# A change to a kernel

A Trainium2 kernel in raw Bass. Each change is traced through the code before it is run; then its result is given, and at the end why.

## The inputs

The reference program's inputs, by name, type and shape:

~~~text
L0_attn_x: float32 [16, 512, 128]
L0_attn_ln1_g: float32 [128]
L0_attn_ln1_b: float32 [128]
L0_attn_WQ: float32 [128, 128]
L0_attn_bQ: float32 [128]
L0_attn_WK: float32 [128, 128]
L0_attn_bK: float32 [128]
L0_attn_WV: float32 [128, 128]
L0_attn_bV: float32 [128]
L0_attn_WO: float32 [128, 128]
L0_attn_bO: float32 [128]
L0_attn_Wg: float32 [128, 128]
L0_attn_bg: float32 [128]
L0_attn_A: float32 [64]
L0_attn_Bw: float32 [128, 64]
L0_attn_Cw: float32 [64, 128]
L0_attn_ln2_g: float32 [128]
L0_attn_ln2_b: float32 [128]
L0_attn_W1: float32 [128, 512]
L0_attn_b1: float32 [512]
L0_attn_W2: float32 [512, 128]
L0_attn_b2: float32 [128]
L0_ffn_norm_weight: float32 [128]
L0_ffn_gate_weight: bfloat16 [8, 128]
L0_ffn_gate_bias: bfloat16 [8]
L0_ffn_mlp1_weight: bfloat16 [8, 256, 128]
L0_ffn_mlp1_bias: bfloat16 [8, 256]
L0_ffn_mlp2_weight: bfloat16 [8, 128, 128]
L0_ffn_mlp2_bias: bfloat16 [8, 128]
~~~

## The kernel

This version passes the check below. Parts that the changes do not touch are left out, as marked.

~~~python
from contextlib import ExitStack
import numpy as np
import concourse.bass as bass
from concourse import mybir
ALU = mybir.AluOpType
ACT = mybir.ActivationFunctionType
AX = mybir.AxisListType
F32 = mybir.dt.float32
BF16 = mybir.dt.bfloat16
B, T, D = 16, 512, 128
P = 128
NT = T // P
H, DH = 16, 8
NPAIR = H // 2
HG = 4
NG = H // HG
NCH = NG * NT
N = 64
DFF = 512
NJ = DFF // P
E, I = 8, 128
VW = 32
NPART = 3
# ... lines 24 to 33 left out
        self.sem, self.per = sem, per
def build(nc, a, out):
    with ExitStack() as ctx:
        def sb(name, shape, dt=F32):
            return ctx.enter_context(nc.sbuf_tensor(name, shape, dt))
        def signal(name, per):
            return Signal(ctx.enter_context(nc.semaphore(name)), per)
        ps = ctx.enter_context(nc.psum_tensor("ps", [P, 8, 512], F32))
        def bank(k):
# ... lines 43 to 48 stand in the diff
        identb = sb("identb", [P, P], BF16)
        mask = sb("mask", [P, 2, 2 * P], BF16)
# ... lines 51 to 53 left out
        zrow = sb("zrow", [NPART, T], BF16)
        wq, wk, wv, wo, wg = (sb(n, [P, P]) for n in ("wq", "wk", "wv", "wo", "wg"))
        bw = sb("bw", [P, P])
        cw = sb("cw", [P, P])
        ncw = sb("ncw", [P, P])
        w1 = sb("w1", [P, DFF])
        w2 = sb("w2", [P, NJ, P])
        cols = {n: sb(n, [P, 1]) for n in ("ln1_g", "ln1_b", "bQ", "bK", "ln2_g", "ln2_b")}
        b1c = sb("b1c", [P, NJ])
        acol = sb("acol", [P, 1])
        rows = {n: sb("row_" + n, [P, P]) for n in ("bV", "bg", "b2", "nw")}
        gbias_b = sb("gbias_b", [P, E], BF16)
        gbias = sb("gbias", [P, E])
        gw = sb("gw", [P, E], BF16)
        m1 = sb("m1", [P, E, 2, P], BF16)
        m2 = sb("m2", [P, E, P])
        mb_b = sb("mb_b", [P, E, 2], BF16)
        mbias = sb("mbias", [P, E, 2])
        b2st = sb("b2st", [P, P], BF16)
# ... lines 73 to 77 left out
        xn = sb("xn", [P, 2, NT, D])
        xc = sb("xc", [P, 2, NT, D], BF16)
        junk = sb("junk", [P, NT, D], BF16)
        h0 = sb("h0", [P, NT, D])
# ... lines 82 to 87 stand in the diff
        kr = sb("kr", [P, T])
        qz = [sb(f"qz{i}", [P, NPAIR, 2, T], BF16) for i in range(2)]
        kd = [sb(f"kd{i}", [P, NPAIR, T], BF16) for i in range(2)]
        va = sb("va", [P, 2, NT, H, VW])
        st = sb("st", [P, 2, T])
        gpre = sb("gpre", [P, NT, D])
        gth = sb("gth", [P, 2, NT, D])
        mx = sb("mx", [P, NT, H])
        mr = sb("mr", [P, NT, H])
        nm = sb("nm", [P, NT, NPART, H], BF16)
        nmT = sb("nmT", [NPART * H, T], BF16)
# ... lines 99 to 105 left out
        aoT = sb("aoT", [P, T])
        lg = sb("lg", [P, NT, E], BF16)
        dl = sb("dl", [P, NT, E, E])
        bt = sb("bt", [P, NT, E, E])
        rank = sb("rank", [P, NT, E])
        lmax = sb("lmax", [P, NT])
        ld = sb("ld", [P, NT, E])
        ex = sb("ex", [P, NT, E])
        exs = sb("exs", [P, NT, E])
        zs = sb("zs", [P, NT])
        zr = sb("zr", [P, NT])
        cmb = sb("cmb", [P, NT, E])
        cr = sb("cr", [P, NT, E])
        cp = sb("cp", [P, NT, P], BF16)
        cT = sb("cT", [P, 2, T], BF16)
# ... lines 121 to 127 stand in the diff
        st2 = sb("st2", [P, NT, 6])
        mv2 = sb("mv2", [P, NT, 2])
        v2t = sb("v2t", [P, NT])
        r3 = sb("r3", [P, NT])
        h2 = sb("h2", [P, NT, D])
        h2T = sb("h2T", [P, T])
        hid = sb("hid", [P, NJ, T])
        sres = sb("sres", [P, NT, D])
# ... lines 136 to 146 stand in the diff
        weights_in = signal("weights_in", 1)
        pad_in = signal("pad_in", 1)
        expert_ps = signal("expert_ps", 1)
        expert_sb = signal("expert_sb", 1)
        consts = signal("consts", 1)
        x_in = signal("x_in", 16)
        xr_in = signal("xr_in", 16)
        xn_copied = signal("xn_copied", 16)
        xc_copied = signal("xc_copied", 16)
        stacks_in = signal("stacks_in", 16 * 6)
        qk_out = signal("qk_out", 16 * 6)
# ... lines 158 to 173 stand in the diff
        k_ps = signal("k_ps", 1)
        v_ps = signal("v_ps", 1)
        u_ps = signal("u_ps", 1)
        g_ps = signal("g_ps", 1)
        qkhi_ok = signal("qkhi_ok", 2)
        qkr_ok = signal("qkr_ok", 2)
        qkmid_ok = signal("qkmid_ok", 2)
        qklo_ok = signal("qklo_ok", 2)
        v_ok = signal("v_ok", 1)
        st_ok = signal("st_ok", 1)
        gpre_ok = signal("gpre_ok", 1)
        gth_ok = signal("gth_ok", 1)
        s_ps = signal("s_ps", 2 * NCH)
# ... lines 187 to 189 left out
        nmT_ok = signal("nmT_ok", 1)
        sT_ps = signal("sT_ps", NCH)
        exp_ok = signal("exp_ok", NCH)
# ... lines 193 to 199 left out
        aoT_ok = signal("aoT_ok", 1)
        wo_ps = signal("wo_ps", 1)
        cw_ps = signal("cw_ps", 1)
        t1_ok = signal("t1_ok", 1)
        s1_ok = signal("s1_ok", 1)
        x1_ok = signal("x1_ok", 1)
        x1b_ok = signal("x1b_ok", 1)
        st2_ok = signal("st2_ok", 1)
        mv2_ok = signal("mv2_ok", 1)
        r3_step = signal("r3_step", 2)
        h2_ok = signal("h2_ok", 1)
        h2T_ps = signal("h2T_ps", 1)
        h2T_ok = signal("h2T_ok", 1)
        w1_ps = signal("w1_ps", NJ)
        hid_ok = signal("hid_ok", NJ)
# ... lines 215 to 224 stand in the diff
        up_ps = signal("up_ps", E)
        ga_ok = signal("ga_ok", E)
        lin_ok = signal("lin_ok", E)
        clip_ok = signal("clip_ok", E)
        gc_ok = signal("gc_ok", E)
        act_ok = signal("act_ok", E)
        down_ps = signal("down_ps", E)
        cb_ok = signal("cb_ok", 1)
        z_ok = signal("z_ok", 1)
        zth_ok = signal("zth_ok", 1)
        y_ok = signal("y_ok", 1)
        w_ok = signal("w_ok", 1)
        ob_ok = signal("ob_ok", 1)
        spare = {}
        def apart(eng, b):
            if not isinstance(b, int):
                eng.sem_inc(spare[eng], 1)
        def set_spare(eng, name):
            spare[eng] = ctx.enter_context(nc.semaphore(name))
        def done(signal, batch, count=None):
            value = batch * signal.per + (signal.per if count is None else count)
            if isinstance(value, int) and value <= 0:
                return consts.sem, CONSTS
            return signal.sem, value
# ... lines 249 to 293 left out
        def has(b, lo=0):
            return not isinstance(b, int) or lo <= b < B
# ... lines 296 to 353 left out
        def _(pe):
# ... lines 355 to 366 left out
            def score_t(b, q, n):
# ... lines 368 to 370 left out
                    pe.wait_ge(*done(shift_in, b))
                if n >= 2:
# ... lines 373 to 380 stand in the diff
                    p = 2 * g + pr
                    o = bank(2 * (n % 2) + pr).rearrange("p (r q) -> p r q", r=2)[:, :, 0:w_q]
                    mm = nc.tensor.matmul(o, kd[q][:, p, P * j:P * (j + 1)], qz[q][:, p, :, P * j:P * j + w_q],
                                          start=True, stop=True)
                mm.then_inc(sT_ps.sem, 1)
            def score(b, q, n, pr):
# ... lines 387 to 394 stand in the diff
                o = bank(4 + pr).rearrange("p (r k) -> p r k", r=2)
                p = 2 * g + pr
                for par in range(2):
                    nc.tensor.matmul(o[:, par, lo:], qz[q][:, p, par, P * i:P * (i + 1)],
                                     kd[q][:, p, P * (i - 1) + lo:P * (i + 1)], start=par == 0, stop=False,
                                     skip_group_check=True)
                nc.tensor.matmul(o[:, :, lo:], identb[:], mask[:, :, lo:], start=False, stop=True,
                                 skip_group_check=True).then_inc(s_ps.sem, 1)
            def values(b, q, n):
                g, j = n // NT, n % NT
# ... lines 405 to 411 stand in the diff
                for c in range(HG):
                    mm = nc.tensor.matmul(ps[32 * c:32 * (c + 1), 6, P * j:P * j + w_q], va[:, q, j, HG * g + c, :],
                                          pt[:, n % NPT, c, 0:w_q], start=j == 0, stop=True,
                                          skip_group_check=True)
                mm.then_inc(pv_ps.sem, 1)
# ... lines 417 to 425 left out
            def turn4(k, src):
                for t in range(NT):
                    mm = nc.tensor.transpose(k[:, P * t:P * (t + 1)], src(t), identb[:] if src(t).dtype == BF16 else ident[:])
                return mm
            def body(b, q):
                main, nxt, nx2 = has(b), has(b + 1), has(b + 2)
                for n in range(NCH + 4):
# ... lines 433 to 436 left out
                    if nxt and n < NCH:
                        score(b + 1, 1 - q, n, 1)
                    if main and 3 <= n < NCH + 3:
                        values(b, q, n - 3)
                    if main and n >= 7 and (n - 7) % NT == 0 and n < NCH + 3:
# ... lines 442 to 451 stand in the diff
                        nc.tensor.matmul(bank(1), wq[:], hT[:], start=True, stop=True).then_inc(q_ps.sem, 1)
                        nc.tensor.matmul(bank(2), wk[:], hT[:], start=True, stop=True).then_inc(k_ps.sem, 1)
# ... lines 454 to 502 stand in the diff
                    for s in range(2):
                        nc.tensor.matmul(bank(k + s), m1[:, e, s], nfT[:, q], start=True, stop=True)
                    nc.tensor.matmul(bank(k + 2), sel[:, e], cT[:, q], start=True, stop=True).then_inc(up_ps.sem, 1)
# ... lines 506 to 554 stand in the diff
        def _(act):
            for k in range(6):
                act.wait_ge(expert_ps.sem, k + 1)
                dst = m1[:, 2 * k:2 * k + 2].rearrange("p e s i -> p (e s i)") if k < 4 else \
                    m2[:, 4 * (k - 4):4 * (k - 3)].rearrange("p e d -> p (e d)")
                nc.scalar.activation(dst, bank_bf(k), ACT.Copy).then_inc(expert_sb.sem, 1)
            all_set(act)
            def body(b, q):
# ... lines 563 to 571 left out
                for n in range(NCH + 4):
# ... lines 573 to 586 left out
                    if nx2 and n == 7:
                        act.wait_ge(*done(xn_ok, b + 2))
                        act.wait_ge(*done(xc_copied, b))
                        nc.scalar.activation(xc[:, q], xn[:, q], ACT.Copy).then_inc(xc_ok.sem, 1)
                    if nx2 and 10 <= n < 10 + NT:
                        t = n - 10
# ... lines 593 to 604 stand in the diff
                    for n, (signal_ps, dst, bias) in enumerate(((q_ps, qp, "bQ"), (k_ps, kp, "bK"))):
                        act.wait_ge(*done(signal_ps, b + 2))
# ... lines 607 to 617 stand in the diff
                    nc.scalar.activation(aoT[:], bank(7), ACT.Copy).then_inc(aoT_ok.sem, 1)
                    for e in range(E):
                        act.wait_ge(*done(up_ps, b, e + 1))
                        if e >= 2:
                            act.wait_ge(*done(gc_ok, b, e - 1))
                        else:
                            act.wait_ge(*done(gc_ok, b - 1))
                        if e >= 2:
                            act.wait_ge(*done(act_ok, b, e - 1))
                        else:
# ... lines 628 to 650 stand in the diff
            for dst, value in BLANKS:
                nc.vector.memset(dst, value).then_inc(blank_set.sem, 1)
# ... lines 653 to 657 left out
            nc.vector.tensor_scalar(ncw[0:N, :], cw[0:N, :], -1.0, None, ALU.mult).then_inc(consts.sem, 1)
            nc.vector.tensor_copy(mbias[:, :, 0:1], mb_b[:, :, 0:1]).then_inc(consts.sem, 1)
# ... lines 660 to 700 stand in the diff
            def route_rank(b):
                dve.wait_ge(*done(lg_ok, b))
                shape = [P, NT, E, E]
                nc.vector.tensor_tensor(dl[:], lg[:].unsqueeze(2).to_broadcast(shape), lg[:].unsqueeze(3).to_broadcast(shape),
                                        ALU.subtract).then_inc(route.sem, 1)
                nc.vector.tensor_reduce(lmax[:], lg[:], AX.X, ALU.max).then_inc(route.sem, 1)
                dve.wait_ge(*done(route, b, 2))
                nc.vector.tensor_tensor(bt[:], dl[:], tie[:].unsqueeze(1).to_broadcast(shape), ALU.is_gt).then_inc(route.sem, 1)
# ... lines 709 to 762 stand in the diff
                        nc.vector.tensor_scalar(nm[:, :, 0], mx[:], -1.0, None, ALU.mult).then_inc(nm_step.sem, 1)
                        dve.wait_ge(*done(nm_step, b + 1, 1))
                        nc.vector.scalar_tensor_tensor(out=mr[:], in0=mx[:], scalar=-1.0, in1=nm[:, :, 0], op0=ALU.mult, op1=ALU.subtract).then_inc(nm_step.sem, 1)
                        dve.wait_ge(*done(nm_step, b + 1, 2))
                        nc.vector.tensor_copy(nm[:, :, 1], mr[:]).then_inc(nm_step.sem, 1)
# ... lines 768 to 780 left out
                if nx2:
# ... lines 782 to 788 left out
                    shape = [P, NT, H, DH]
                    nc.vector.tensor_tensor(va[:, q, :, :, 0:DH], bank_t(3).rearrange("p t (h v) -> p t h v", v=DH),
                                            rows["bV"][:].rearrange("p (h v) -> p h v", v=DH).unsqueeze(1).to_broadcast(shape), ALU.add).then_inc(v_ok.sem, 1)
# ... lines 792 to 858 stand in the diff
        def _(pool):
            pool.wait_ge(blank_set.sem, len(BLANKS))
            sg = lambda i: i.then_inc(pool_set.sem, 1)
            for m in (ident, identb):
# ... lines 863 to 879 left out
            def body(b, q):
                main, nxt, nx2 = has(b), has(b + 1), has(b + 2)
                for n in range(NCH + 1):
# ... lines 883 to 891 left out
                        sel1.then_inc(pt_ok.sem, 1)
                    if n == 1 and has(b - 1):
# ... lines 894 to 900 stand in the diff
                    if nx2 and n == 6:
                        pool.wait_ge(*done(r1_step, b + 2))
                        nc.gpsimd.tensor_tensor(vv[:], mv[:, :, 1], r1[:], ALU.mult).then_inc(r2_step.sem, 1)
                        pool.wait_ge(*done(r2_step, b + 2, 1))
                        nc.gpsimd.tensor_tensor(vt[:], vv[:], r1[:], ALU.mult).then_inc(r2_step.sem, 1)
# ... lines 906 to 946 left out
~~~

## The check

Each version is built for the chip and then run in the instruction-level simulator with its race detector on. The run must end, and the outputs must be finite and agree with the reference within bounds. A version can fail by a data race, a semaphore race, a deadlock, NaN or inf, wrong values, a read of memory that it has not written, or a refusal by the build. The simulator fills memory that was never written with NaN and refuses most reads of bytes that still belong to an earlier tile.

## Change 1, to the kernel above

~~~diff
--- before.py
+++ after.py
@@ -43,6 +43,8 @@
             return ps[:, k, :]
         def bank_t(k):
             return ps[:, k, :].rearrange("p (t d) -> p t d", t=NT)
+        def bank_bf2(k):
+            return ps[:, k, :].bitcast(BF16)[:, T:]
         def bank_bf(k):
             return ps[:, k, :].bitcast(BF16)[:, 0:T]
         ident = sb("ident", [P, P])
@@ -82,6 +84,7 @@
         nf = sb("nf", [P, NT, D], BF16)
         hT = sb("hT", [P, T])
         nfT = sb("nfT", [P, 2, T], BF16)
+        nfn = sb("nfn", [P, T], BF16)
         qp = sb("qp", [P, NPART, T], BF16)
         kp = sb("kp", [P, NPART, T], BF16)
         qr = sb("qr", [P, T])
@@ -121,7 +124,6 @@
         xnr = sb("xnr", [P, NT, D])
         xcr = sb("xcr", [P, NT, D], BF16)
         xr = sb("xr", [P, NT, D])
-        t1 = sb("t1", [P, NT, D])
         s1 = sb("s1", [P, NT, D])
         x1 = sb("x1", [P, NT, D])
         x1b = sb("x1b", [P, NT, D])
@@ -136,11 +138,10 @@
         ga = sb("ga", [P, 2, T])
         lin = sb("lin", [P, 2, T])
         gc = sb("gc", [P, 2, T])
-        act_t = sb("act_t", [P, 2, T])
+        act_t = sb("act_t", [P, 3, T])
         cb = sb("cb", [P, NT, D], BF16)
         z = sb("z", [P, NT, D], BF16)
         zth = sb("zth", [P, NT, D])
-        w = sb("w", [P, NT, D])
         ob = sb("ob", [P, NT, D])
         blank_set = signal("blank_set", 1)
         pool_set = signal("pool_set", 1)
@@ -158,16 +159,16 @@
         nm_out = signal("nm_out", 16)
         shift_in = signal("shift_in", 16 * 2)
         out_st = signal("out_st", 16)
-        stats_ok = signal("stats_ok", 1)
+        stats_ok = signal("stats_ok", 2)
         mv_ok = signal("mv_ok", 1)
         r1_step = signal("r1_step", 2)
         r2_step = signal("r2_step", 4)
-        xn_ok = signal("xn_ok", 1)
+        xn_ok = signal("xn_ok", 2)
         xc_ok = signal("xc_ok", 1)
-        sq_ok = signal("sq_ok", 1)
+        sq_ok = signal("sq_ok", 2)
         rs_step = signal("rs_step", 2)
         h0_ok = signal("h0_ok", NT)
-        nf_ok = signal("nf_ok", 1)
+        nf_ok = signal("nf_ok", 2)
         hT_ps = signal("hT_ps", 1)
         hT_ok = signal("hT_ok", 1)
         q_ps = signal("q_ps", 1)
@@ -215,10 +216,11 @@
         w2_ps = signal("w2_ps", 1)
         s_ok = signal("s_ok", 1)
         nfT_ps = signal("nfT_ps", 1)
+        nfn_ok = signal("nfn_ok", 1)
         nfT_ok = signal("nfT_ok", 1)
         lg_ps = signal("lg_ps", 1)
         lg_ok = signal("lg_ok", 1)
-        route = signal("route", 12)
+        route = signal("route", 13)
         ex_ok = signal("ex_ok", 1)
         cT_ps = signal("cT_ps", 1)
         cT_ok = signal("cT_ok", 1)
@@ -373,8 +375,8 @@
                     pe.wait_ge(*done(exp_ok, b, n - 1))
                 else:
                     pe.wait_ge(*done(hid_ok, b - 1))
-                    if has(b + 1):
-                        for s in (nfT_ok, st_ok, qkr_ok, v_ok):
+                    if isinstance(b, int) and b == 0:
+                        for s in (st_ok, qkr_ok, v_ok):
                             pe.wait_ge(*done(s, b + 1))
                 w_q = 2 * P if j < NT - 1 else P
                 for pr in range(2):
@@ -387,8 +389,8 @@
                 g, i = n // NT, n % NT
                 if n == 0:
                     pe.wait_ge(*done(stacks_in, b))
-                    pe.wait_ge(*done(s_ok, b - 2))
-                    pe.wait_ge(*done(lg_ok, b))
+                    pe.wait_ge(*done(gc_ok, b - 2, E))
+                    pe.wait_ge(*done(gpre_ok, b))
                 else:
                     pe.wait_ge(*done(mx_ok, b, 2 * n - 1 + pr))
                 lo = 0 if i else P
@@ -405,7 +407,9 @@
                 pe.wait_ge(*done(pt_ok, b, n + 1))
                 if n == 0:
                     pe.wait_ge(*done(v_ok, b))
-                    pe.wait_ge(*done(h2T_ok, b - 1))
+                    pe.wait_ge(*done(s_ok, b - 1))
+                    if isinstance(b, int) and b == 0:
+                        pe.wait_ge(*done(lg_ok, b + 1))
                 elif j == 0:
                     pe.wait_ge(*done(ot_ok, b, g))
                 w_q = 2 * P if j < NT - 1 else P
@@ -442,10 +446,11 @@
                         turn_out(b, (n - 7) // NT)
                     if nx2 and n == NCH:
                         pe.wait_ge(*done(h0_ok, b + 2))
-                        pe.wait_ge(*done(exp_ok, b, NCH))
-                        if not main:
-                            pe.wait_ge(*done(hid_ok, b - 1))
-                        pe.wait_ge(*done(nfT_ok, b + 1))
+                        if main:
+                            pe.wait_ge(*done(exp_ok, b, NCH))
+                        else:
+                            for s in (st_ok, qkr_ok, v_ok):
+                                pe.wait_ge(*done(s, b + 1))
                         turn4(bank(0), lambda t: h0[:, t]).then_inc(hT_ps.sem, 1)
                     if nx2 and n == NCH + 2:
                         pe.wait_ge(*done(hT_ok, b + 2))
@@ -454,49 +459,44 @@
                 if main:
                     turn_out(b, NG - 1)
                 if nx2:
+                    nc.tensor.matmul(bank(0), bw[:], hT[:], start=True, stop=True).then_inc(u_ps.sem, 1)
                     for t in range(NT):
                         mm = nc.tensor.matmul(bank_t(3)[:, t], hT[:, P * t:P * (t + 1)], wv[:], start=True, stop=True)
                     mm.then_inc(v_ps.sem, 1)
                 if nxt:
                     pe.wait_ge(*done(nm_step, b + 1))
                     apart(pe, b)
-                    turn = bank_bf(4)[0:NPART * H, :]
                     for t in range(NT):
-                        mm = nc.tensor.transpose(turn[:, P * t:P * (t + 1)], nm[:, t].rearrange("p r h -> p (r h)"), identb[:])
+                        mm = nc.tensor.transpose(bank_bf(5)[0:NPART * H, P * t:P * (t + 1)], nm[:, t].rearrange("p r h -> p (r h)"), identb[:])
                     mm.then_inc(nm_ps.sem, 1)
                     pe.wait_ge(*done(route, b + 1))
-                    turn4(bank_bf(5), lambda t: cp[:, t]).then_inc(cT_ps.sem, 1)
+                    turn4(bank_bf2(5), lambda t: cp[:, t]).then_inc(cT_ps.sem, 1)
                 if nx2:
+                    if not main:
+                        pe.wait_ge(*done(gpre_ok, b + 1))
                     for t in range(NT):
-                        if t == 0:
-                            pe.wait_ge(*done(nmT_ok, b + 1))
                         mm = nc.tensor.matmul(bank_t(4)[:, t], hT[:, P * t:P * (t + 1)], wg[:], start=True, stop=True)
                     mm.then_inc(g_ps.sem, 1)
                 if main:
+                    pe.wait_ge(*done(st_ok, b))
+                    if nxt:
+                        for s in (nmT_ok, cT_ok):
+                            pe.wait_ge(*done(s, b + 1))
+                    for t in range(NT):
+                        nc.tensor.matmul(bank_t(5)[:, t], st[:, q, P * t:P * (t + 1)], cw[:], start=True, stop=True)
+                    for t in range(NT):
+                        mm = nc.tensor.matmul(bank_t(6)[:, t], st[:, q, P * t:P * (t + 1)], ncw[:], start=t == 0, stop=False,
+                                              skip_group_check=True)
+                    mm.then_inc(cw_ps.sem, 1)
                     pe.wait_ge(*done(ao_ok, b, NG))
                     turn4(bank(7), lambda t: ao[:, t]).then_inc(aoT_ps.sem, 1)
-                    pe.wait_ge(*done(st_ok, b))
-                    if nxt:
-                        pe.wait_ge(*done(cT_ok, b + 1))
-                    for t in range(NT):
-                        mm = nc.tensor.matmul(bank_t(5)[:, t], st[:, q, P * t:P * (t + 1)], cw[:], start=True, stop=True)
-                    mm.then_inc(cw_ps.sem, 1)
-                    pe.wait_ge(*done(aoT_ok, b))
-                    for t in range(NT):
-                        nc.tensor.matmul(bank_t(6)[:, t], aoT[:, P * t:P * (t + 1)], wo[:], start=True, stop=False)
-                        mm = nc.tensor.matmul(bank_t(6)[:, t], st[:, q, P * t:P * (t + 1)], ncw[:], start=False, stop=True)
-                    mm.then_inc(wo_ps.sem, 1)
-                if nx2:
-                    nc.tensor.matmul(bank(0), bw[:], hT[:], start=True, stop=True).then_inc(u_ps.sem, 1)
                 def up(e):
                     k = 3 * (e % 2)
                     if e < 2 and nx2:
-                        for s in ((st_ok, qkr_ok), (v_ok, gpre_ok, s1_ok))[e]:
-                            pe.wait_ge(*done(s, b if s is s1_ok else b + 2))
-                    elif e == 1:
+                        for s in ((st_ok, qkr_ok), (v_ok, gpre_ok))[e]:
+                            pe.wait_ge(*done(s, b + 2))
+                    if e == 1:
                         pe.wait_ge(*done(s1_ok, b))
-                        if nxt:
-                            pe.wait_ge(*done(nmT_ok, b + 1))
                     elif e >= 2:
                         pe.wait_ge(*done(ga_ok, b, e - 1))
                         pe.wait_ge(*done(gc_ok, b, e - 1))
@@ -506,49 +506,67 @@
                 def down(e):
                     pe.wait_ge(*done(act_ok, b, e + 1))
                     for t in range(NT):
-                        mm = nc.tensor.matmul(bank_t(7)[:, t], act_t[:, e % 2, P * t:P * (t + 1)], m2[:, e], start=False,
+                        mm = nc.tensor.matmul(bank_t(7)[:, t], act_t[:, e % 3, P * t:P * (t + 1)], m2[:, e], start=False,
                                               stop=e == E - 1, skip_group_check=True)
                     mm.then_inc(down_ps.sem, 1)
+                def router():
+                    turn4(bank_bf(6), lambda t: nf[:, t]).then_inc(nfT_ps.sem, 1)
+                def logits():
+                    pe.wait_ge(*done(nfn_ok, b + 2))
+                    for t in range(NT):
+                        mm = nc.tensor.matmul(bank(6)[:, T // 2 + E * t:T // 2 + E * (t + 1)], nfn[:, P * t:P * (t + 1)], gw[:], start=True, stop=True)
+                    mm.then_inc(lg_ps.sem, 1)
+                def mlp_up(j):
+                    if j == 0:
+                        pe.wait_ge(*done(h2T_ok, b))
+                    elif j == 1:
+                        pe.wait_ge(*done(ga_ok, b, E - 1))
+                    elif j == 3:
+                        pe.wait_ge(*done(gc_ok, b, E - 1))
+                    nc.tensor.matmul(bank((6, 0, 1, 2)[j]), w1[:, P * j:P * (j + 1)], h2T[:], start=True, stop=True).then_inc(w1_ps.sem, 1)
                 if main:
-                    for e in range(E + 1):
-                        if e < E:
-                            up(e)
-                        if e == 0:
-                            for t in range(NT):
-                                nc.tensor.matmul(bank_t(7)[:, t], cT[:, q, P * t:P * (t + 1)], b2st[:], start=t == 0,
-                                                 stop=False, skip_group_check=True)
-                        else:
-                            down(e - 1)
-                        if e == 4:
+                    pe.wait_ge(*done(nfT_ok, b))
+                    up(0)
+                    pe.wait_ge(*done(aoT_ok, b))
+                    for t in range(NT):
+                        mm = nc.tensor.matmul(bank_t(6)[:, t], aoT[:, P * t:P * (t + 1)], wo[:], start=False, stop=True,
+                                              skip_group_check=True)
+                    mm.then_inc(wo_ps.sem, 1)
+                    up(1)
+                    for t in range(NT):
+                        nc.tensor.matmul(bank_t(7)[:, t], cT[:, q, P * t:P * (t + 1)], b2st[:], start=t == 0,
+                                         stop=False, skip_group_check=True)
+                    for e in range(2, E):
+                        if e == 6:
                             pe.wait_ge(*done(h2_ok, b))
+                            if nx2:
+                                pe.wait_ge(*done(lg_ok, b + 2))
+                            turn4(bank(6), lambda t: h2[:, t]).then_inc(h2T_ps.sem, 1)
+                        up(e)
+                        if nx2 and e == 3:
+                            pe.wait_ge(*done(nf_ok, b + 2))
                             pe.wait_ge(*done(t1_ok, b))
-                            turn4(bank(6), lambda t: h2[:, t]).then_inc(h2T_ps.sem, 1)
-                if nx2:
-                    pe.wait_ge(*done(nf_ok, b + 2))
-                    if main:
-                        pe.wait_ge(*done(gc_ok, b, E))
-                    else:
-                        pe.wait_ge(*done(qkr_ok, b + 2))
-                    turn4(bank_bf(2), lambda t: nf[:, t]).then_inc(nfT_ps.sem, 1)
-                    pe.wait_ge(*done(nfT_ok, b + 2))
-                    pe.wait_ge(*done(cT_ok, b + 1))
-                    for t in range(NT):
-                        mm = nc.tensor.matmul(bank(5)[:, E * t:E * (t + 1)], nfT[:, q, P * t:P * (t + 1)], gw[:], start=True, stop=True)
-                    mm.then_inc(lg_ps.sem, 1)
-                if main:
-                    pe.wait_ge(*done(h2T_ok, b))
-                    pe.wait_ge(*done(gc_ok, b, E))
-                    pe.wait_ge(*done(ga_ok, b, E))
-                    for j, k in enumerate((0, 1, 3, 2)):
-                        if j == 3:
-                            pe.wait_ge(*done(nfT_ok, b + 2)) if nx2 else None
-                        nc.tensor.matmul(bank(k), w1[:, P * j:P * (j + 1)], h2T[:], start=True, stop=True).then_inc(w1_ps.sem, 1)
+                            router()
+                        if nx2 and e == 4:
+                            logits()
+                        down(e - 2)
+                    mlp_up(0)
+                    mlp_up(1)
+                    down(E - 2)
+                    mlp_up(2)
+                    mlp_up(3)
+                    down(E - 1)
                     for t in range(NT):
                         for j in range(NJ):
                             if t == 0:
                                 pe.wait_ge(*done(hid_ok, b, j + 1))
-                            mm = nc.tensor.matmul(bank_t(4)[:, t], hid[:, j, P * t:P * (t + 1)], w2[:, j], start=j == 0, stop=j == NJ - 1)
+                            mm = nc.tensor.matmul(bank_t(6)[:, t], hid[:, j, P * t:P * (t + 1)], w2[:, j], start=j == 0, stop=j == NJ - 1)
                     mm.then_inc(w2_ps.sem, 1)
+                elif nx2:
+                    pe.wait_ge(*done(nf_ok, b + 2))
+                    pe.wait_ge(*done(lg_ok, b + 1))
+                    router()
+                    logits()
             set_spare(pe, "pe_waited")
             schedule(pe, body)
         @block.scalar
@@ -593,12 +611,12 @@
                         act.wait_ge(*done(r2_step, b + 2))
                         act.wait_ge(*done(hT_ps, b + 1))
                         nc.scalar.activation(h0[:, t], xn[:, q, t], ACT.Copy, scale=r2[:, t:t + 1]).then_inc(h0_ok.sem, 1)
-                    if nxt and n == 5:
+                    if nxt and n == 1:
                         act.wait_ge(*done(route, b + 1, 4))
                         nc.scalar.activation(ex[:], ld[:], ACT.Exp).then_inc(ex_ok.sem, 1)
                     if nx2 and n == NCH:
                         act.wait_ge(*done(hT_ps, b + 2))
-                        act.wait_ge(*done(u_ps, b + 1))
+                        act.wait_ge(*done(g_ps, b + 1))
                         nc.scalar.activation(hT[:], bank(0), ACT.Identity, bias=cols["ln1_b"][:], scale=cols["ln1_g"][:]).then_inc(hT_ok.sem, 1)
                 if nx2:
                     act.wait_ge(*done(stacks_in, b + 1))
@@ -607,11 +625,16 @@
                         nc.scalar.activation(dst[:, 0], bank(1 + n), ACT.Identity, bias=cols[bias][:]).then_inc(qkhi_ok.sem, 1)
                 if nxt:
                     act.wait_ge(*done(nm_ps, b + 1))
+                    act.wait_ge(*done(cT_ps, b + 1))
                     act.wait_ge(*done(shift_in, b))
-                    nc.scalar.activation(nmT[:], bank_bf(4)[0:NPART * H, :], ACT.Copy).then_inc(nmT_ok.sem, 1)
-                    act.wait_ge(*done(cT_ps, b + 1))
+                    nc.scalar.activation(nmT[:], bank_bf(5)[0:NPART * H, :], ACT.Copy).then_inc(nmT_ok.sem, 1)
                     act.wait_ge(*done(down_ps, b - 1))
-                    nc.scalar.activation(cT[:, 1 - q], bank_bf(5), ACT.Copy).then_inc(cT_ok.sem, 1)
+                    nc.scalar.activation(cT[:, 1 - q], bank_bf2(5), ACT.Copy).then_inc(cT_ok.sem, 1)
+                def router_in():
+                    act.wait_ge(*done(nfT_ps, b + 2))
+                    act.wait_ge(*done(nfT_ok, b + 1))
+                    act.wait_ge(*done(lg_ps, b + 1))
+                    nc.scalar.activation(nfn[:], bank_bf(6), ACT.Copy).then_inc(nfn_ok.sem, 1)
                 if main:
                     act.wait_ge(*done(aoT_ps, b))
                     act.wait_ge(*done(wo_ps, b - 1))
@@ -628,23 +651,22 @@
                             act.wait_ge(*done(act_ok, b - 1))
                         nc.scalar.activation(lin[:, e % 2], bank(3 * (e % 2) + 1), ACT.Identity, bias=mbias[:, e, 1:2]).then_inc(lin_ok.sem, 1)
                         nc.scalar.activation(ga[:, e % 2], bank(3 * (e % 2)), ACT.Gelu_apprx_sigmoid, bias=mbias[:, e, 0:1]).then_inc(ga_ok.sem, 1)
-                        if e == 4:
+                        if nx2 and e == 3:
+                            router_in()
+                        if e == 6:
                             act.wait_ge(*done(h2T_ps, b))
                             act.wait_ge(*done(w1_ps, b - 1))
                             nc.scalar.activation(h2T[:], bank(6), ACT.Identity, bias=cols["ln2_b"][:], scale=cols["ln2_g"][:]).then_inc(h2T_ok.sem, 1)
-                if main:
-                    act.wait_ge(*done(down_ps, b))
-                    act.wait_ge(*done(z_ok, b - 1))
-                    nc.scalar.activation(cb[:], bank_t(7), ACT.Copy).then_inc(cb_ok.sem, 1)
-                if nx2:
-                    act.wait_ge(*done(nfT_ps, b + 2))
-                    nc.scalar.activation(nfT[:, q], bank_bf(2), ACT.Copy).then_inc(nfT_ok.sem, 1)
-                if main:
-                    for j, k in enumerate((0, 1, 3, 2)):
+                    for j, k in enumerate((6, 0, 1, 2)):
                         act.wait_ge(*done(w1_ps, b, j + 1))
                         if j == 0:
                             act.wait_ge(*done(w2_ps, b - 1))
                         nc.scalar.activation(hid[:, j], bank(k), ACT.Gelu, bias=b1c[:, j:j + 1]).then_inc(hid_ok.sem, 1)
+                    act.wait_ge(*done(down_ps, b))
+                    act.wait_ge(*done(z_ok, b - 1))
+                    nc.scalar.activation(cb[:], bank_t(7), ACT.Copy).then_inc(cb_ok.sem, 1)
+                elif nx2:
+                    router_in()
             schedule(act, body)
         @block.vector
         def _(dve):
@@ -660,41 +682,47 @@
             nc.vector.tensor_scalar(mbias[:, :, 1:2], mb_b[:, :, 1:2], 1.0, None, ALU.add).then_inc(consts.sem, 1)
             nc.vector.tensor_copy(gbias[:], gbias_b[:]).then_inc(consts.sem, 1)
             all_set(dve)
-            def finish(b):
-                dve.wait_ge(*done(zth_ok, b))
-                nc.vector.scalar_tensor_tensor(out=zth[:], in0=zth[:], scalar=1.0, in1=z[:], op0=ALU.add, op1=ALU.mult).then_inc(y_ok.sem, 1)
-                dve.wait_ge(*done(y_ok, b))
-                dve.wait_ge(*done(s_ok, b))
-                dve.wait_ge(*done(ob_ok, b - 1))
-                nc.vector.scalar_tensor_tensor(out=w[:], in0=zth[:], scalar=0.5, in1=sres[:], op0=ALU.mult, op1=ALU.mult).then_inc(w_ok.sem, 1)
-            def norm_stats(b, q):
-                dve.wait_ge(*done(x_in, b))
-                dve.wait_ge(*done(mv_ok, b - 1))
-                for t in range(NT):
+            def finish(b, part):
+                if part == 0:
+                    dve.wait_ge(*done(zth_ok, b))
+                    nc.vector.scalar_tensor_tensor(out=zth[:], in0=zth[:], scalar=1.0, in1=z[:], op0=ALU.add, op1=ALU.mult).then_inc(y_ok.sem, 1)
+                else:
+                    dve.wait_ge(*done(y_ok, b))
+                    dve.wait_ge(*done(s_ok, b))
+                    nc.vector.scalar_tensor_tensor(out=sres[:], in0=zth[:], scalar=0.5, in1=sres[:], op0=ALU.mult, op1=ALU.mult).then_inc(w_ok.sem, 1)
+            def norm_stats(b, q, tiles):
+                if tiles[0] == 0:
+                    dve.wait_ge(*done(x_in, b))
+                    dve.wait_ge(*done(mv_ok, b - 1))
+                for t in tiles:
                     bn = nc.vector.bn_stats(stats[:, t], xl[:, q, t])
                 bn.then_inc(stats_ok.sem, 1)
+            def norm_moments(b):
                 dve.wait_ge(*done(stats_ok, b))
                 dve.wait_ge(*done(xn_ok, b - 1))
                 apart(dve, b)
                 for t in range(NT):
                     bn = nc.vector.bn_aggr(mv[:, t], stats[:, t])
                 bn.then_inc(mv_ok.sem, 1)
-            def norm_x(b, q):
-                dve.wait_ge(*done(r1_step, b))
-                dve.wait_ge(*done(xn_copied, b - 2))
-                for t in range(NT):
+            def norm_x(b, q, tiles):
+                if tiles[0] == 0:
+                    dve.wait_ge(*done(r1_step, b))
+                    dve.wait_ge(*done(xn_copied, b - 2))
+                for t in tiles:
                     ts = nc.vector.tensor_scalar(xn[:, q, t], xl[:, q, t], mv[:, t, 0:1], r1[:, t:t + 1], ALU.subtract, ALU.mult)
                 ts.then_inc(xn_ok.sem, 1)
-            def squares(b, q):
-                dve.wait_ge(*done(xc_ok, b))
-                dve.wait_ge(*done(rs_step, b - 1))
-                for t in range(NT):
+            def squares(b, q, tiles):
+                if tiles[0] == 0:
+                    dve.wait_ge(*done(xc_ok, b))
+                    dve.wait_ge(*done(rs_step, b - 1))
+                for t in tiles:
                     tr = nc.vector.tensor_tensor_reduce(junk[:, t], xc[:, q, t], xc[:, q, t], 1.0, 0.0, ALU.mult, ALU.add, sq[:, t:t + 1])
                 tr.then_inc(sq_ok.sem, 1)
-            def norm_f(b, q):
-                dve.wait_ge(*done(rs_step, b))
-                dve.wait_ge(*done(nfT_ps, b - 1))
-                for t in range(NT):
+            def norm_f(b, q, tiles):
+                if tiles[0] == 0:
+                    dve.wait_ge(*done(rs_step, b))
+                    dve.wait_ge(*done(nfT_ps, b - 1))
+                for t in tiles:
                     ts = nc.vector.scalar_tensor_tensor(out=nf[:, t], in0=xc[:, q, t], scalar=rs[:, t:t + 1], in1=rows["nw"][:],
                                                         op0=ALU.mult, op1=ALU.mult)
                 ts.then_inc(nf_ok.sem, 1)
@@ -709,54 +737,63 @@
                 nc.vector.tensor_tensor(ld[:], lg[:], lmax[:].unsqueeze(2).to_broadcast([P, NT, E]), ALU.subtract).then_inc(route.sem, 1)
                 dve.wait_ge(*done(route, b, 4))
                 nc.vector.tensor_reduce(rank[:], bt[:], AX.X, ALU.add).then_inc(route.sem, 1)
-            def route_mix(b):
-                dve.wait_ge(*done(route, b, 5))
-                dve.wait_ge(*done(ex_ok, b))
-                nc.vector.scalar_tensor_tensor(out=exs[:], in0=rank[:], scalar=2.0, in1=ex[:], op0=ALU.is_lt, op1=ALU.mult).then_inc(route.sem, 1)
-                dve.wait_ge(*done(route, b, 6))
-                nc.vector.tensor_reduce(zs[:], exs[:], AX.X, ALU.add).then_inc(route.sem, 1)
-                dve.wait_ge(*done(route, b, 7))
-                nc.vector.reciprocal(zr[:], zs[:]).then_inc(route.sem, 1)
-                dve.wait_ge(*done(route, b, 8))
-                nc.vector.tensor_tensor(cmb[:], exs[:], zr[:].unsqueeze(2).to_broadcast([P, NT, E]), ALU.mult).then_inc(route.sem, 1)
-                dve.wait_ge(*done(route, b, 9))
-                dve.wait_ge(*done(cT_ps, b - 1))
-                nc.vector.tensor_copy(cp[:, :, 0:E], cmb[:]).then_inc(route.sem, 1)
-                dve.wait_ge(*done(route, b, 10))
-                nc.vector.tensor_tensor(cr[:], cmb[:], cp[:, :, 0:E], ALU.subtract).then_inc(route.sem, 1)
-                dve.wait_ge(*done(route, b, 11))
-                nc.vector.tensor_copy(cp[:, :, E:2 * E], cr[:]).then_inc(cpm.sem, 1)
-                dve.wait_ge(*done(cpm, b))
-                nc.vector.tensor_tensor(cp[:, :, 2 * E:3 * E], cr[:], cp[:, :, E:2 * E], ALU.subtract).then_inc(route.sem, 1)
-            cpm = signal("cpm", 1)
+            def route_mix(b, part):
+                if part == 0:
+                    dve.wait_ge(*done(route, b, 5))
+                    dve.wait_ge(*done(ex_ok, b))
+                    nc.vector.scalar_tensor_tensor(out=exs[:], in0=rank[:], scalar=2.0, in1=ex[:], op0=ALU.is_lt, op1=ALU.mult).then_inc(route.sem, 1)
+                    dve.wait_ge(*done(route, b, 6))
+                    nc.vector.tensor_reduce(zs[:], exs[:], AX.X, ALU.add).then_inc(route.sem, 1)
+                elif part == 1:
+                    dve.wait_ge(*done(route, b, 7))
+                    nc.vector.reciprocal(zr[:], zs[:]).then_inc(route.sem, 1)
+                    dve.wait_ge(*done(route, b, 8))
+                    nc.vector.tensor_tensor(cmb[:], exs[:], zr[:].unsqueeze(2).to_broadcast([P, NT, E]), ALU.mult).then_inc(route.sem, 1)
+                elif part == 2:
+                    dve.wait_ge(*done(route, b, 9))
+                    dve.wait_ge(*done(cT_ps, b - 1))
+                    nc.vector.tensor_copy(cp[:, :, 0:E], cmb[:]).then_inc(route.sem, 1)
+                    dve.wait_ge(*done(route, b, 10))
+                    nc.vector.tensor_tensor(cr[:], cmb[:], cp[:, :, 0:E], ALU.subtract).then_inc(route.sem, 1)
+                else:
+                    dve.wait_ge(*done(route, b, 11))
+                    nc.vector.tensor_copy(cp[:, :, E:2 * E], cr[:]).then_inc(route.sem, 1)
+                    dve.wait_ge(*done(route, b, 12))
+                    nc.vector.tensor_tensor(cp[:, :, 2 * E:3 * E], cr[:], cp[:, :, E:2 * E], ALU.subtract).then_inc(route.sem, 1)
             def body(b, q):
                 main, nxt, nx2 = has(b), has(b + 1), has(b + 2)
+                def logits_in():
+                    dve.wait_ge(*done(lg_ps, b + 2))
+                    dve.wait_ge(*done(route, b + 1))
+                    nc.vector.tensor_tensor(lg[:], bank(6)[:, T // 2:T // 2 + NT * E].rearrange("p (t e) -> p t e", e=E),
+                                            gbias[:].unsqueeze(1).to_broadcast([P, NT, E]), ALU.add).then_inc(lg_ok.sem, 1)
                 for n in range(NCH + 5):
-                    if nxt and n < NCH:
-                        g, i = n // NT, n % NT
-                        lo = 0 if i else P
-                        for pr in range(2):
-                            dve.wait_ge(*done(s_ps, b + 1, 2 * n + pr + 1))
+                    g, i = n // NT, n % NT
+                    for pr in range(2):
+                        step = 2 * n + pr
+                        if nxt and n < NCH:
+                            lo = 0 if i else P
+                            dve.wait_ge(*done(s_ps, b + 1, step + 1))
                             if n == 0:
                                 dve.wait_ge(*done(nm_step, b))
                             src = bank(4 + pr).rearrange("p (r k) -> p r k", r=2)[:, :, lo:]
                             h = HG * g + 2 * pr
                             nc.vector.tensor_reduce(mx[:, i, h:h + 2], src, AX.X, ALU.max).then_inc(mx_ok.sem, 1)
-                    if n == 0 and has(b - 1):
-                        finish(b - 1)
-                    if nx2:
-                        if n == 3:
-                            norm_stats(b + 2, q)
-                        if n == 6:
-                            norm_x(b + 2, q)
-                        if n == 8:
-                            squares(b + 2, q)
-                        if n == 13:
-                            norm_f(b + 2, q)
-                    if nxt and n == 2:
-                        route_rank(b + 1)
-                    if nxt and n == 8:
-                        route_mix(b + 1)
+                        if has(b - 1) and step in (1, 3):
+                            finish(b - 1, step // 2)
+                        if nx2:
+                            if step in (5, 6):
+                                norm_stats(b + 2, q, (0, 1) if step == 5 else (2, 3))
+                            if step == 7:
+                                norm_moments(b + 2)
+                            if step in (12, 13):
+                                norm_x(b + 2, q, (0, 1) if step == 12 else (2, 3))
+                            if step in (18, 19):
+                                squares(b + 2, q, (0, 1) if step == 18 else (2, 3))
+                            if step in (26, 28):
+                                norm_f(b + 2, q, (0, 1) if step == 26 else (2, 3))
+                        if nxt and 8 <= step < 12:
+                            route_mix(b + 1, step - 8)
                     if nxt and n == NCH:
                         dve.wait_ge(*done(mx_ok, b + 1))
                         dve.wait_ge(*done(nm_ps, b))
@@ -792,67 +829,73 @@
                     dve.wait_ge(*done(g_ps, b + 2))
                     dve.wait_ge(*done(gth_ok, b + 1))
                     nc.vector.tensor_tensor(gpre[:], bank_t(4), rows["bg"][:].unsqueeze(1).to_broadcast([P, NT, D]), ALU.add).then_inc(gpre_ok.sem, 1)
+                if nx2:
+                    dve.wait_ge(*done(u_ps, b + 2))
+                    dve.wait_ge(*done(cw_ps, b))
+                    nc.vector.tensor_tensor_scan(st[0:N, q], acol[0:N, :].to_broadcast([N, T]), bank(0)[0:N], 0.0, ALU.mult, ALU.add).then_inc(st_ok.sem, 1)
                 if main:
                     dve.wait_ge(*done(cw_ps, b))
                     dve.wait_ge(*done(xn_copied, b))
                     nc.vector.tensor_tensor(s1[:], bank_t(5), xnr[:], ALU.add).then_inc(s1_ok.sem, 1)
-                    dve.wait_ge(*done(wo_ps, b))
-                    dve.wait_ge(*done(gth_ok, b))
-                    nc.vector.scalar_tensor_tensor(out=t1[:], in0=gth[:, q], scalar=1.0, in1=bank_t(6), op0=ALU.add, op1=ALU.mult).then_inc(t1_ok.sem, 1)
-                    dve.wait_ge(*done(t1_ok, b))
-                    dve.wait_ge(*done(s1_ok, b))
-                    dve.wait_ge(*done(x1b_ok, b - 1))
-                    nc.vector.scalar_tensor_tensor(out=x1[:], in0=t1[:], scalar=0.5, in1=s1[:], op0=ALU.mult, op1=ALU.add).then_inc(x1_ok.sem, 1)
-                if nx2:
-                    dve.wait_ge(*done(u_ps, b + 2))
-                    dve.wait_ge(*done(wo_ps, b))
-                    nc.vector.tensor_tensor_scan(st[0:N, q], acol[0:N, :].to_broadcast([N, T]), bank(0)[0:N], 0.0, ALU.mult, ALU.add).then_inc(st_ok.sem, 1)
-                if main:
-                    dve.wait_ge(*done(x1_ok, b))
-                    for t in range(NT):
-                        bn = nc.vector.bn_stats(st2[:, t], x1[:, t])
-                    bn.then_inc(st2_ok.sem, 1)
-                    dve.wait_ge(*done(st2_ok, b))
-                    apart(dve, b)
-                    for t in range(NT):
-                        bn = nc.vector.bn_aggr(mv2[:, t], st2[:, t])
-                    bn.then_inc(mv2_ok.sem, 1)
                     for e in range(E):
                         k = 3 * (e % 2)
                         dve.wait_ge(*done(up_ps, b, e + 1))
-                        if e >= 2:
-                            dve.wait_ge(*done(act_ok, b, e - 1))
                         dve.wait_ge(*done(lin_ok, b, e + 1))
                         nc.vector.tensor_scalar(lin[:, e % 2], lin[:, e % 2], 1.0 - LIMIT, 1.0 + LIMIT, ALU.max, ALU.min).then_inc(clip_ok.sem, 1)
                         dve.wait_ge(*done(ga_ok, b, e + 1))
+                        if e >= 2:
+                            dve.wait_ge(*done(act_ok, b, e - 1))
                         nc.vector.scalar_tensor_tensor(out=gc[:, e % 2], in0=ga[:, e % 2], scalar=G_LIMIT, in1=bank(k + 2),
                                                        op0=ALU.min, op1=ALU.mult).then_inc(gc_ok.sem, 1)
                         dve.wait_ge(*done(gc_ok, b, e + 1))
-                        if e >= 2:
-                            dve.wait_ge(*done(down_ps, b, e - 1))
+                        if e >= 3:
+                            dve.wait_ge(*done(down_ps, b, e - 2))
                         else:
                             dve.wait_ge(*done(down_ps, b - 1))
                         dve.wait_ge(*done(clip_ok, b, e + 1))
-                        nc.vector.tensor_tensor(act_t[:, e % 2], lin[:, e % 2], gc[:, e % 2], ALU.mult).then_inc(act_ok.sem, 1)
-                        if e == 2:
+                        nc.vector.tensor_tensor(act_t[:, e % 3], lin[:, e % 2], gc[:, e % 2], ALU.mult).then_inc(act_ok.sem, 1)
+                        if e == 0:
+                            dve.wait_ge(*done(wo_ps, b))
+                            dve.wait_ge(*done(gth_ok, b))
+                            dve.wait_ge(*done(x1b_ok, b - 1))
+                            dve.wait_ge(*done(h2_ok, b - 1))
+                            nc.vector.scalar_tensor_tensor(out=x1[:], in0=gth[:, q], scalar=1.0, in1=bank_t(6), op0=ALU.add, op1=ALU.mult).then_inc(t1_ok.sem, 1)
+                            dve.wait_ge(*done(t1_ok, b))
+                            dve.wait_ge(*done(s1_ok, b))
+                            nc.vector.scalar_tensor_tensor(out=x1[:], in0=x1[:], scalar=0.5, in1=s1[:], op0=ALU.mult, op1=ALU.add).then_inc(x1_ok.sem, 1)
+                        if e == 1:
+                            dve.wait_ge(*done(x1_ok, b))
+                            for t in range(NT):
+                                bn = nc.vector.bn_stats(st2[:, t], x1[:, t])
+                            bn.then_inc(st2_ok.sem, 1)
+                            dve.wait_ge(*done(st2_ok, b))
+                            apart(dve, b)
+                            for t in range(NT):
+                                bn = nc.vector.bn_aggr(mv2[:, t], st2[:, t])
+                            bn.then_inc(mv2_ok.sem, 1)
+                        if e == 4:
                             dve.wait_ge(*done(r3_step, b))
                             dve.wait_ge(*done(h2T_ps, b - 1))
                             for t in range(NT):
                                 ts = nc.vector.tensor_scalar(h2[:, t], x1[:, t], mv2[:, t, 0:1], r3[:, t:t + 1], ALU.subtract, ALU.mult)
                             ts.then_inc(h2_ok.sem, 1)
+                        if nx2 and e == 5:
+                            logits_in()
+                elif nx2:
+                    logits_in()
+                if nx2:
+                    dve.wait_ge(*done(nfn_ok, b + 2))
+                    nc.vector.tensor_copy(nfT[:, q], nfn[:]).then_inc(nfT_ok.sem, 1)
+                    route_rank(b + 2)
                 if main:
                     dve.wait_ge(*done(cb_ok, b))
                     dve.wait_ge(*done(xc_copied, b))
                     nc.vector.tensor_tensor(z[:], xcr[:], cb[:], ALU.add).then_inc(z_ok.sem, 1)
-                if nx2:
-                    dve.wait_ge(*done(lg_ps, b + 2))
-                    dve.wait_ge(*done(route, b + 1))
-                    nc.vector.tensor_tensor(lg[:], bank(5)[:, 0:NT * E].rearrange("p (t e) -> p t e", e=E),
-                                            gbias[:].unsqueeze(1).to_broadcast([P, NT, E]), ALU.add).then_inc(lg_ok.sem, 1)
                 if main:
                     dve.wait_ge(*done(w2_ps, b))
                     dve.wait_ge(*done(x1b_ok, b))
-                    nc.vector.tensor_tensor(sres[:], bank_t(4), x1b[:], ALU.add).then_inc(s_ok.sem, 1)
+                    dve.wait_ge(*done(ob_ok, b - 1))
+                    nc.vector.tensor_tensor(sres[:], bank_t(6), x1b[:], ALU.add).then_inc(s_ok.sem, 1)
             set_spare(dve, "dve_waited")
             schedule(dve, body)
         @block.gpsimd
@@ -894,7 +937,7 @@
                         pool.wait_ge(*done(w_ok, b - 1))
                         pool.wait_ge(*done(xr_in, b - 1))
                         pool.wait_ge(*done(out_st, b - 2))
-                        nc.gpsimd.tensor_tensor(ob[:], w[:], xr[:], ALU.add).then_inc(ob_ok.sem, 1)
+                        nc.gpsimd.tensor_tensor(ob[:], sres[:], xr[:], ALU.add).then_inc(ob_ok.sem, 1)
                     if nx2 and n == 4:
                         pool.wait_ge(*done(mv_ok, b + 2))
                         inv_root(r1[:], r1t[:], mv[:, :, 1], 1.0, r1_step, b + 2, 0, ((xn_ok, b + 1, None),))
~~~

### Trace

1. Hunks in order.
- `bank_bf2(k)`: bf16 elements 512..1023 of a bank, bytes 1024..2047.
- SBUF: `nfn` added (1 KiB per partition), `act_t` grows by 2 KiB, `t1` and `w` go (2 KiB each).
- Signals: `stats_ok`, `xn_ok`, `sq_ok` and `nf_ok` have per 2, `route` has 13, `nfn_ok` is new, `cpm` goes.
- PE: entry waits of `score_t`, `score`, `values` and the hT turn; `u` earlier; nm and cT turns both in bank 5; cw/ncw before aoT; wo onto ncw in bank 6; router and logits in bank 6; `down` two behind `up`; MLP in banks 6, 0, 1, 2; w2 output in bank 6.
- ACT: `ex` at n == 1, `router_in`, `cb` after `hid`.
- DVE: work in halves keyed by `step`, x1 in place, `st` earlier, nfT copied from nfn, `route_rank` at the body's end, `sres` in place.
- Pool: `ob` reads `sres`.

2. Space falls by 1 KiB. Counts: each halved helper increments once per call and is called at two steps (5/6, 12/13, 18/19, 26/28), so 2. `route`: rank gives 5, mix parts give 2+2+2+2, total 13. `done(route, b, 12)` now covers the former `cpm` point.

3. Bank 5, nm and cT. nm goes to bytes 0..1023, cT to 1024..2047. Can ACT read nmT while PE writes cT in the same bank? The Trainium skill's PSUM page makes that a collision, but ACT waits `cT_ps` before the nmT copy. nm itself waits `nm_step(b+1)`, which follows every mx read of banks 4 and 5. cw into bank 5 waits `nmT_ok` and `cT_ok` of b+1. In body 15 (no nxt) the earlier reader is gc(14, 7), covered by `act_ok` in `down(7)`.

4. `score(1)` in body 0 writes bank 5; is the ACT copy of cT(0) finished? Body -1 is not main, so PE has no explicit `cT_ok(0)` wait. However body -1 ends in `logits`, which waits `nfn_ok(1)`, and that ACT instruction follows the cT copy on a strict FIFO queue. Bank 4 is covered by `gpre_ok(b)`; later bodies by `gc_ok(b - 2, E)`, after which lin, ga and gc of the odd experts are read.

5. Banks 0..3. `score_t(b)` needs readers of body b-1 gone. hid j=1,2,3 read banks 0,1,2; ga(7), the last reader of bank 3, precedes hid on ACT; `hid_ok(b-1)` covers all. For b=0, `st_ok(1)`, `qkr_ok(1)`, `v_ok(1)` are waited. `isinstance(b, int) and b == 0` would miss a symbolic 0, but symbolic b makes `has(b - 1)` true, and `finish(-1)` would then run on no data, so 0 has to be peeled. `u` overwrites bank 0 after `hT_ok`, waited at NCH+2. The hT buffer's last reader is now g, and ACT waits `g_ps(b+1)`.

6. Bank 6, ncw and wo. ncw t=0 starts and clears the bank's bits; t=1..3 with start=False overwrite; wo with start=False finds every bit set and adds. That is correct only if nothing else starts in bank 6 in between: only `up(0)` runs there, banks 0..2. Entry: the lines of `turn_out` and of ot are left out; the last `turn_out` precedes ncw on PE and consumes ot. ncw is now ahead of `ao_ok`, so could turn_out's own output be in bank 6? Apart from `pt_ok`, `values` of group g+1 waits only `ot_ok(b, g + 1)`, the ot copy of group g, and refills all 512 columns, which the passing code could not allow, and `turn4(bank(7), ...)` after `ao_ok` points to bank 7.

7. Bank 6 afterwards. x1's first op reads it and signals `t1_ok`; router (e == 3) waits `t1_ok`. ACT reads the turned nf, `nfn_ok`; logits go to columns 256..287, beyond the bf16 bytes 0..1023. DVE reads at e == 5, `lg_ok`; the h2 turn waits `lg_ok(b+2)` and `h2_ok` (which follows t1 where nx2 is false). `mlp_up(0)` waits `h2T_ok`; w2 waits `hid_ok` 1 first; `values(b+1)` waits `s_ok(b)`. For b=0, `lg_ok(1)`. Closed throughout.

8. Expert loop, can it lock? PE: up0, wo, up1, b2st, up2, down0, up3, router, down1, up4, logits, down2, up5, down3, h2 turn, up6, down4, up7, down5, mlp0, mlp1, down6, mlp2, mlp3, down7. act(3) needs down0, act(5) needs down2: both earlier. DVE e=0 waits `wo_ps`, which needs aoT, copied by ACT before expert 0. Logits are issued before up5, and DVE reads them after act(5), so the h2 turn's `lg_ok` arrives without up6. ACT's h2T after ga(6) needs only the turn issued before up6. `act_t[:, e % 3]` reuse waits count e-2, meaning down(e-3). No cycle.

9. MLP banks: bank 0 waits `ga_ok(b, 7)`, so ga(6); bank 1's lin(6) precedes it on ACT; bank 2 waits `gc_ok(b, 7)`, so gc(6). Correct.

10. Was `cb` protected by coming before hid? Formerly `hid_ok` implied it; now cb follows hid, and bank 7 is refilled by `turn_out` in the next body. exp(b+1, 0) follows cb on ACT, and the first `turn_out` follows values, which wait `pt_ok`, produced after exp. Ordered transitively.

11. nfT and nfn. DVE writes `nfT[:, q]` after expert 7, where it waited `up_ps(b, 8)`, so all reads of batch b ended. nfn's rewrite waits `nfT_ok(b+1)` and `lg_ps(b+1)`. `up(0)` waits `nfT_ok(b)`.

12. Router chain. lg's rewrite waits `route(b+1)`, reached only after `ex_ok(b+1)`, so ld and ex are free. `ex` at n == 1 needs `route(b+1, 4)`, made at the end of the previous body, body -2 for batch 0. route_mix at steps 8..11 waits `ex_ok`; no cycle.

13. In-place buffers. x1's first write waits `x1b_ok(b-1)` and `h2_ok(b-1)`; its second waits `t1_ok` and `s1_ok`. sres is finished after `s_ok`, read by Pool after `w_ok`, and rewritten after `ob_ok(b-1)`, which Pool issues at n == 1 of this body. `st[:, q]` is rewritten after `cw_ps(b)`, now signalled behind both cw and ncw.

14. Pacing of the halves: step 7 feeds Pool's r1 at n == 4, and step 12 waits it; mx of step 12 is already issued, so PE and ACT have run past n=4. Steps 18 and 26 have similar slack: `score` of n=14 needs mx count 27, met by step 26. The Pool lines for rs are left out.

15. Weighing: no fault was found. The riskiest new access is wo accumulating onto ncw in bank 6, with router and logits following there; `pe.wait_ge(*done(t1_ok, b))` and the `lg_ok(b + 2)` wait close it. The remaining doubt lies in left-out lines of Pool, `turn_out` and the scheduler. The forecast is a pass.

Verdict before the run: it passes the check (chance of passing: 82 in 100).

### Result

The version passed the check.

## Why change 1 passed

A near version failed with a data race:

~~~text
PsumBankConflict: PSUM bank conflict (core 0): Activation READ(ps) and the earlier PE WRITE(ps) both use PSUM bank 5, partitions 0-31, and nothing orders them: the earlier instruction is PE instruction #162 and engine Activation is only synchronized with PE instructions through #158.
Prior Instruction I-607 :  PE Matmult out=[dt.bfloat16@ps_set+6016:[[8192, 128], [1, 128]]] in=[dt.bfloat16@identb_set:[[128, 128], [1, 128]], dt.bfloat16@cp_set+384:[[512, 128], [1, 128]]] start_tensor_calc=True stop_tensor_calc=True is_transpose=True tile_size=(128, 128) tile_position=(0, 0)  update:S[cT_ps]++1
[cut]
~~~

From that version to this one:

~~~diff
--- before.py
+++ after.py
@@ -626,7 +626,7 @@
                 if nxt:
                     act.wait_ge(*done(nm_ps, b + 1))
+                    act.wait_ge(*done(cT_ps, b + 1))
                     act.wait_ge(*done(shift_in, b))
                     nc.scalar.activation(nmT[:], bank_bf(5)[0:NPART * H, :], ACT.Copy).then_inc(nmT_ok.sem, 1)
-                    act.wait_ge(*done(cT_ps, b + 1))
                     act.wait_ge(*done(down_ps, b - 1))
                     nc.scalar.activation(cT[:, 1 - q], bank_bf2(5), ACT.Copy).then_inc(cT_ok.sem, 1)
~~~

The rule comes from the Trainium skill's PSUM page: TensorE and ScalarE may not use one bank and 32-partition quadrant at the same time, even at different columns. The near version's message says the same.

Both turns now share bank 5. nm goes to `bank_bf(5)`, bytes 0..1023 and 48 partitions; cT goes to `bank_bf2(5)`, bytes 1024..2047. PE issues the cT turn directly after the nm turn, held back only by `route`, so `nm_ps` alone says nothing about the cT writes.

In the near version ACT waited only `nm_ps` and `shift_in` before its nmT copy. Instruction #162 in the message is the last cT transpose: offset 6016 = 5·1024 + 512 + 384, with `cp_set+384`. ACT was synchronized through #158, four PE instructions earlier, which is likely the last nm transpose. The reader is likely the nmT copy, since the cT copy already waited `cT_ps`.

Moving `act.wait_ge(*done(cT_ps, b + 1))` above the nmT copy orders both copies after all writes of both turns. Afterwards `cw` in bank 5 waits `nmT_ok` and `cT_ok`. In body -1, which is not main, `logits` waits `nfn_ok`, an ACT instruction behind the cT copy.

The trace in hindsight. The forecast was right. Step 3 decided it: it names the shared bank 5, the collision rule and the `cT_ps` wait ahead of the nmT copy, which the near version had only after it; step 4 closes the case without `cw`.

Step 6 is false in "only `up(0)` runs there": between ncw and wo, PE also runs `turn4(bank(7), lambda t: ao[:, t])`. That turn is in bank 7, so the bits of bank 6 stay set and the conclusion holds.

Step 6 on `turn_out`, step 10 on `pt_ok` and step 14 on "PE and ACT have run past n=4" rested on left-out lines or inference; a mx at step 12 shows scores into n = 6 on PE, and ACT's place only through the `exp_ok` wait in `score_t`, whose call is left out. The pass settles these for the simulator only; a chip run is not run.

To carry over. When a change packs two PE outputs into different bytes of one PSUM bank, check that the reader of the first output also waits for the writes of the second, or that those writes wait for that reader, because the conflict goes by bank and quadrant, not by column.
